# A change to a kernel

A Trainium2 kernel in raw Bass. Each change is traced through the code before it is run; then its result is given, and at the end why.

## The inputs

From the reference program:

~~~python
kernel_name = 'mk_adj_preln_d1_adj_128_6d1711'
_drawn_inputs = setup_inputs
def setup_inputs(seed: int = 0):
    np.random.seed(seed)
    _w = jnp.asarray
    def _rec_inputs():
        import jax
        import jax.numpy as jnp
        _gk = jax.random.key(seed)
        x = -9.806e-05 + 1 * jax.random.normal(jax.random.fold_in(_gk, 1), (8192, 128), jnp.float32)
        _w = (1.0 + jnp.arange(8192, dtype=jnp.float32)) ** -0.5
        _w = _w / _w.mean()
        _pij = jnp.clip(0.000488281 * _w[:, None] * _w[None, :], 0.0, 1.0)
        _a = jax.random.uniform(jax.random.fold_in(_gk, 2), (8192, 8192)) < _pij
        _a = jnp.logical_or(_a, jnp.eye(8192, dtype=bool))
        _af = _a.astype(jnp.float32)
        _af = _af * jax.random.uniform(jax.random.fold_in(_gk, 3), (8192, 8192), jnp.float32, 0.05, 1)
        adj = _af
        return x, adj
    x, adj = _rec_inputs()
    def _L0_gnn_setup():
        import jax, jax.numpy as jnp
        import numpy as np
        def _lap_mul(A, x):
            d = 1.0 / jnp.sqrt(jnp.sum(A, axis=-1))
            return d[:, None] * (A @ (d[:, None] * x))
        key = jax.random.key(seed)
        k1, k2, k3, k4, k5, k6 = jax.random.split(key, 6)
        N, D_IN, D_OUT = (4096, 128, 128)
        x = jax.random.normal(k1, (N, D_IN), dtype=jnp.float32)
        A = jax.random.uniform(k2, (N, N), dtype=jnp.float32)
        s1 = 1.0 / np.sqrt(D_IN)
        W1 = jax.random.uniform(k3, (D_IN, D_OUT), minval=-s1, maxval=s1, dtype=jnp.float32)
        b1 = jax.random.uniform(k4, (D_OUT,), minval=-s1, maxval=s1, dtype=jnp.float32)
        W2 = jax.random.uniform(k5, (D_IN, D_OUT), minval=-s1, maxval=s1, dtype=jnp.float32)
        b2 = jax.random.uniform(k6, (D_OUT,), minval=-s1, maxval=s1, dtype=jnp.float32)
        return {'x': x, 'A': A, 'W1': W1, 'b1': b1, 'W2': W2, 'b2': b2, 'sigma': 1, 'k': 4}
    _L0_gnn_all = _L0_gnn_setup()
    _L0_gnn_in = {k: v for k, v in _L0_gnn_all.items() if k in ('W1', 'b1', 'W2', 'b2', )}
    del _L0_gnn_all
    return {
        "x": x,
        "adj": adj,
        "L0_gnn_W1": _L0_gnn_in["W1"],
        "L0_gnn_b1": _L0_gnn_in["b1"],
        "L0_gnn_W2": _L0_gnn_in["W2"],
        "L0_gnn_b2": _L0_gnn_in["b2"],
    }
def setup_inputs(seed=0):
    import zlib
    import numpy as np
    out = dict(_drawn_inputs(seed))
    spreads = {}
    factors = {}
    for name, (base, spread) in spreads.items():
        noise = np.random.default_rng([zlib.crc32(name.encode()), seed]).standard_normal(out[name].shape)
        drawn = base * np.exp(spread * noise) if base else spread * noise
        out[name] = jnp.asarray(drawn.astype(out[name].dtype))
    for name, factor in factors.items():
        out[name] = (out[name] * factor).astype(out[name].dtype)
    return out
~~~

## The kernel

This version passes the check below. Parts that the changes do not touch are left out, as marked.

~~~python
from contextlib import ExitStack
import concourse.bass as bass
import concourse.mybir as mybir
import numpy as np
P = 128
N = 8192
D = 128
TILES = N // P
SLAB = 512
SLABS = N // SLAB
QT = SLAB // P
QUADS = TILES // QT
GROUPS = 8
SPG = SLABS // GROUPS
QPG = QUADS // GROUPS
PREPS = 4
# ... lines 17 to 19 left out
PARTS = 4
PART_QUADS = QUADS // PARTS
PART_TILES = TILES // PARTS
RING = 4
BLOCK = QT * SLAB
HALVES = 2
HALF = BLOCK // HALVES
# ... lines 27 to 38 stand in the diff
    AX = mybir.AxisListType
    ds = bass.ds
    x_tiles = x.rearrange("(t p) d -> p t d", p=P)
    out_tiles = out.rearrange("(t p) d -> p t d", p=P)
    hw2_tiles = hw2_table.rearrange("(t p) d -> p t d", p=P)
    w_tiles = w_table.rearrange("(t p) d -> p t d", p=P)
# ... lines 45 to 51 left out
    def mults_through(g, pos):
        return sum(mult for _, mult in order1(g)[:pos + 1])
    def mults_before(g):
        return sum(SPG * known(i) for i in range(g))
    MULTS1 = mults_before(GROUPS)
    READS1 = SLABS * QUADS
# ... lines 58 to 64 stand in the diff
    ADD_CREDIT = RING
    MULT_CREDIT = RING
    HALF_CREDIT = HALVES * RING
    TURN = 1
    ctx = ExitStack()
    with ctx:
        def sb(name, shape, dt=f32):
            return ctx.enter_context(nc.sbuf_tensor(name, shape, dt))
        def sem(name):
            return ctx.enter_context(nc.semaphore(name))
        place = [-(-nc.sbuf_base // 32) * 32]
        def room(nbytes):
            place[0] += nbytes
            return place[0] - nbytes
        def at(offset, name, shape, dt=f32):
            return nc.alloc_sbuf_tensor_at(name, shape, dt, offset=offset)
        def sb(name, shape, dt=f32):
            size = int(np.prod(shape[1:])) * {f32: 4, f32r: 4, u32: 4, bf16: 2}[dt]
            return at(room(-(-size // 32) * 32), name, shape, dt)
        r1 = room(4 * (N + PADT * P))
        xu = at(r1, "xu", [P, N])
        z_hi = at(r1, "z_hi", [P, N + PADT * P], f32r)
        w_hi = at(r1, "w_hi", [P, TILES, D], f32r)
# ... lines 88 to 95 left out
        z_lo = at(r2, "z_lo", [P, N + PADT * P], f32r)
        w_lo = at(r2, "w_lo", [P, TILES, D], f32r)
# ... lines 98 to 101 left out
        w_all = at(r3, "w_all", [P, TILES, D])
        r4 = room(4 * N)
        y_hi = at(r4, "y_hi", [P, TILES, D], f32r)
        row1 = at(r4, "row1", [P, N])
        gat = at(r4, "gat", [P, QT * TOPK * D])
        near = at(r4 + 8192, "near", [P, QT * D])
        oT = at(r4 + 10240, "oT", [P, SLAB])
# ... lines 109 to 119 stand in the diff
        d_row = at(r6 + 2048, "d_row", [P, SLAB])
        u_sum = at(r6 + 4096, "u_sum", [P, SLAB])
        z_slab = at(r6 + 6144, "z_slab", [P, SLAB])
        zsq = at(r6 + 8192, "zsq", [P, SLAB])
        rest = at(r6 + 10240, "rest", [P, SLAB])
        z2_hi = at(r6, "z2_hi", [P, 2, P], f32r)
        z2_lo = at(r6 + 1024, "z2_lo", [P, 2, P], f32r)
        v_all = at(r6 + 2048, "v_all", [P, PADT + TILES, TOPK])
        i_all = at(r6 + 3584, "i_all", [P, PADT + TILES, TOPK], u32)
        kern = at(r6 + 5120, "kern", [P, TILES, TOPK])
        gather_i = at(r6 + 6144, "gather_i", [P, QT * TOPK], u32)
        top_v = [at(r6 + 6272 + 32 * u, f"top_v{u}", [P, 8]) for u in range(2)]
        top_i = [at(r6 + 6336 + 32 * u, f"top_i{u}", [P, 8], u32) for u in range(2)]
        sq_mid = sb("sq_mid", [P, SLAB], bf16)
        ident = sb("ident", [P, P])
        ones = sb("ones", [P, P])
        neg_ones = sb("neg_ones", [P, P])
        part_rows = sb("part_rows", [P, P], bf16)
# ... lines 138 to 142 left out
        eps_dist = sb("eps_dist", [P, 1])
# ... lines 144 to 146 left out
        rowsum = sb("rowsum", [P, TILES])
        root = sb("root", [P, TILES])
        newton = sb("newton", [P, TILES])
        inverse = sb("inverse", [P, TILES])
        deg = sb("deg", [P, TILES])
        deg2 = sb("deg2", [P, TILES])
        near_sum = sb("near_sum", [P, TILES])
        nsq_col = sb("nsq_col", [P, TILES])
        sq_col = sb("sq_col", [P, TILES])
        assert place[0] <= nc.sbuf_usable_end
        xn = xu[:, :].rearrange("p (t d) -> p t d", d=D)
        psum = ctx.enter_context(nc.psum_tensor("psum", [P, 8 * SLAB], f32))
        def bank(i, n=1):
            return psum[:, i * SLAB:(i + n) * SLAB]
# ... lines 161 to 168 left out
        hi_made = sem("hi_made")
        lo_made = sem("lo_made")
        halves = sem("halves")
# ... lines 172 to 185 left out
        hw2_stored = sem("hw2_stored")
        hw2_loaded = sem("hw2_loaded")
        folded = sem("folded")
        rowsum_ps = sem("rowsum_ps")
        rowsum_saved = sem("rowsum_saved")
# ... lines 191 to 212 left out
        z2_made = sem("z2_made")
        score_ps = sem("score_ps")
        score_saved = sem("score_saved")
        clamped = sem("clamped")
        negated = sem("negated")
        max_found = sem("max_found")
        row_free = sem("row_free")
        top_saved = sem("top_saved")
        dist_made = sem("dist_made")
        kern_made = sem("kern_made")
        sum2_made = sem("sum2_made")
        root2_made = sem("root2_made")
        w_made = sem("w_made")
        w_hi_made = sem("w_hi_made")
        w_lo_made = sem("w_lo_made")
        w_stored = sem("w_stored")
        gather_i_made = sem("gather_i_made")
# ... lines 230 to 235 stand in the diff
        mix_step = sem("mix_step")
        outs_made = sem("outs_made")
        out_stored = sem("out_stored")
        waits_passed = sem("waits_passed")
        def wait_alone(eng, signal, value):
            eng.wait_ge(signal, value)
# ... lines 242 to 256 stand in the diff
            sp.dma_start(xn[:, 0:PREP_TILES, :], x_tiles[:, 0:PREP_TILES, :]).then_inc(x_loaded, 16)
            sp.dma_start(w12[:, 0, :], w1).then_inc(small_loaded, 16)
            sp.dma_start(w12[:, 1, :], w2).then_inc(small_loaded, 16)
            sp.dma_start(b1c[:, :], b1.rearrange("(p a) -> p a", a=1)).then_inc(small_loaded, 16)
            sp.wait_ge(row0_clear, 1)
            sp.dma_start(b2row[0:1, :], b2.rearrange("(a d) -> a d", a=1)).then_inc(small_loaded, 16)
            def load(slab, q, slot):
                sp.dma_start(ring[:, slot, :], at_blocks[slab, q, :, :]).then_inc(block_loaded[slot], 16)
# ... lines 265 to 280 left out
            def slot_free(this):
                wait_alone(sp, halves, this[0] * HALVES + (HALF_CREDIT - HALVES * (RING - 1)))
            sp.wait_ge(added, ADD_CREDIT + SLABS * ADDS)
            for k, (slab, q) in enumerate(blocks2):
                if k < RING:
                    sp.wait_ge(multiplied, MULT_CREDIT + MULTS1 - known(GROUPS - 1)
                               + mults_through(GROUPS - 1, k + QUADS - RING))
                else:
                    sp.wait_ge(halves, (k - RING + 1) * HALVES + HALF_CREDIT)
# ... lines 290 to 323 stand in the diff
                        store_out(slab - 2)
# ... lines 325 to 330 stand in the diff
            load_x(SLABS - 1)
            sp.wait_ge(outs_made, SLABS)
            store_out(SLABS - 1)
            sp.wait_ge(w_stored, 16 * PARTS)
            sp.wait_ge(out_stored, 16 * SLABS)
        @block.gpsimd
        def _(pool):
# ... lines 338 to 363 left out
            pool.wait_ge(z_made, SLABS)
            pool.wait_ge(sq_lo_made, SLABS)
            for u in range(2):
                nc.gpsimd.memset(top_v[u][:, :], 0.0).then_inc(tops_clear, 1)
                nc.gpsimd.memset(top_i[u][:, :], 0).then_inc(tops_clear, 1)
                for z2, z in ((z2_hi, z_hi), (z2_lo, z_lo)):
# ... lines 370 to 395 stand in the diff
                    pool.wait_ge(gathered, slab * (16 * GATHERS))
                    wait_alone(pool, near_made, slab * QT)
                nc.gpsimd.tensor_copy(gather_i[:, :],
                                      i_all[:, ds(slab * QT + PADT, QT), :].rearrange("p a k -> p (a k)")
                                      ).then_inc(gather_i_made, 1)
                wait_alone(pool, gather_i_made, slab + 1)
                for c in range(GATHERS):
                    nc.gpsimd.indirect_dma_start(
                        gat[:, c * D:(c + 1) * D], None, w_table[:, :],
                        bass.IndirectOffsetOnAxis(ap=gather_i[:, c:c + 1], axis=0)).then_inc(gathered, 16)
            gathers(0, True)
            with pool.Fori(1, SLABS) as slab:
                gathers(slab, False)
# ... lines 409 to 414 stand in the diff
            def root_of(slab):
                act.wait_ge(rowsum_ps, slab + (1 + TURN))
                nc.scalar.activation(root[:, 0:QT], row_ps[:, ds(slab * QT, QT)], ACT.Sqrt).then_inc(root_made, 1)
            def y_high(slab):
                wait_alone(act, y_made, slab + 1)
                nc.scalar.activation(y_hi[:, ds(slab * QT, QT), :], hw1[:, ds(slab * QT, QT), :],
                                     ACT.Copy).then_inc(y_hi_made, 1)
            def normalise(part):
                wait_alone(act, centred, part + 1)
# ... lines 424 to 426 left out
                nc.scalar.activation(std[:, :], var[:, :], ACT.Sqrt, bias=eps_ln[:, 0:1],
                                     scale=1.0 / D).then_inc(std_made, 1)
# ... lines 429 to 466 left out
            def high_parts(this):
                arrived(act, this)
                for hf in range(HALVES):
                    act.wait_ge(halves, this[0] * HALVES + (hf + HALF_CREDIT - HIGHS + 1))
                    nc.scalar.activation(a_hi[:, (HALVES * this[2] + hf) % HIGHS, :],
                                         ring[:, this[2], hf * HALF:(hf + 1) * HALF],
                                         ACT.Copy).then_inc(hi_made, 1)
# ... lines 474 to 487 left out
            for k in range(READS2 + 4):
# ... lines 489 to 496 left out
                if k - 1 in start2:
# ... lines 498 to 500 left out
                    if slab < SLABS:
                        if slab:
                            act.wait_ge(z_scaled, slab)
                        act.wait_ge(d_row_ps, slab + (1 + TURN))
# ... lines 505 to 546 stand in the diff
                    if pos == PART_QUADS + 1:
                        act.wait_ge(oT_ps, slab)
            last_pass(1, 1)
            with act.Fori(1, SLABS // 2) as pair:
# ... lines 551 to 554 left out
        def _(dve):
# ... lines 556 to 559 left out
            def step(ins):
                steps[0] += 1
                ins.then_inc(dve_step, 1)
                dve.wait_ge(dve_step, steps[0])
            def inverse_root(dst, src, rt, nt):
                step(nc.vector.reciprocal(dst, rt))
                step(nc.vector.tensor_tensor(nt, dst, dst, ALU.mult))
                step(nc.vector.tensor_tensor(nt, nt, src, ALU.mult))
                step(nc.vector.tensor_scalar(nt, nt, -0.5, 1.5, ALU.mult, ALU.add))
                step(nc.vector.tensor_tensor(dst, dst, nt, ALU.mult))
# ... lines 570 to 586 left out
            for g in range(GROUPS):
                prep = g * SPG < PREP_SLABS
                def sweep1(slab, first=False):
# ... lines 590 to 619 left out
                    nc.vector.tensor_tensor(half[:, :], acc[:, 0:BLOCK // 2], acc[:, BLOCK // 2:BLOCK],
                                            ALU.add).then_inc(folded, 1)
                    dve.wait_ge(folded, slab * 2 + (1 + TURN))
                    dve.wait_ge(rowsum_ps, slab + TURN)
                    nc.vector.tensor_tensor(colsum[:, :], half[:, 0:SLAB], half[:, SLAB:2 * SLAB],
                                            ALU.add).then_inc(folded, 1)
                if g == 0:
                    sweep1(0, True)
                with dve.Fori(max(SPG * g, 1), SPG * (g + 1)) as slab:
                    sweep1(slab)
            def low_parts(this):
                for hf in range(HALVES):
                    here = slice(hf * HALF, (hf + 1) * HALF)
                    dve.wait_ge(hi_made, this[0] * HALVES + (hf + 1))
                    nc.vector.tensor_tensor(ring_lo[:, this[2], here], ring[:, this[2], here],
                                            a_hi[:, (HALVES * this[2] + hf) % HIGHS, :].bitcast(f32),
                                            ALU.subtract).then_inc(lo_made, 1)
            def split_squares(slab):
                if slab:
                    dve.wait_ge(sq_lo_made, slab)
                dve.wait_ge(sq_hi_made, slab + 1)
                nc.vector.tensor_tensor(rest[:, :], bank(5), nsq[:, ds(slab * SLAB, SLAB)],
                                        ALU.subtract).then_inc(sq_rest, 1)
                dve.wait_ge(sq_mid_made, slab + 1)
                dve.wait_ge(sq_rest, slab + (1 + TURN))
                nc.vector.tensor_tensor(nsq[64:96, ds(slab * SLAB, SLAB)], rest[64:96, :], sq_mid[64:96, :],
                                        ALU.subtract).then_inc(sq_lo_made, 1)
# ... lines 647 to 671 left out
            for k in range(READS2 + 4):
# ... lines 673 to 679 left out
                if k == 2:
                    degrees(SLABS - 1)
                    nc.vector.tensor_copy(rowsum[:, :], row_ps).then_inc(rowsum_saved, 1)
# ... lines 683 to 685 left out
                    z_of(start2.index(k) - 1)
                if k - 1 in start2[1:]:
                    z_low(start2.index(k - 1) - 1)
# ... lines 689 to 714 stand in the diff
                rows_c = gat[:, c * TOPK * D:(c + 1) * TOPK * D]
                g3 = rows_c.rearrange("p (k d) -> p k d", d=D)
                weights = kern[:, ds(slab * QT + c, 1), :].rearrange("p t k -> p (t k)")
                nc.vector.tensor_tensor(g3, g3, weights.unsqueeze(2).to_broadcast([P, TOPK, D]),
                                        ALU.mult).then_inc(near_step, 1)
                wait_alone(dve, near_step, slab * QT + (c + 1))
                nc.vector.tensor_reduce(near[:, c * D:(c + 1) * D], rows_c.rearrange("p (k d) -> p d k", d=D),
                                        AX.X, ALU.add).then_inc(near_made, 1)
            def output(slab, stage):
                m3 = mix[:, :].rearrange("p (c d) -> p c d", d=D)
                if stage == 0:
                    dve.wait_ge(near_made, slab * QT + QT)
                    dve.wait_ge(oT_ps, slab + 1)
                    nc.vector.tensor_tensor(mix[:, :], bank(4), near[:, :], ALU.add).then_inc(mix_step, 1)
# ... lines 729 to 732 left out
                elif stage == 2:
                    dve.wait_ge(mix_step, slab * 3 + 2)
                    nc.vector.tensor_tensor(m3, m3, b2all[:, :].unsqueeze(1).to_broadcast([P, QT, D]),
                                            ALU.add).then_inc(mix_step, 1)
                else:
# ... lines 738 to 756 stand in the diff
                    if QUADS // 2 <= pos < QUADS // 2 + 4:
                        output(slab - 1, pos - QUADS // 2)
            last_pass(1)
            with dve.Fori(1, SLABS // 2) as pair:
# ... lines 761 to 767 left out
        def _(pe):
# ... lines 769 to 776 left out
            def prepare(b):
                pe.wait_ge(h_made, b + 1)
                for c in range(QT):
                    ins = nc.tensor.transpose(bank(4)[:, c * P:(c + 1) * P], hs[:, c, :], ident[:, :])
# ... lines 781 to 786 left out
            def product(dst, q, slot, first, last):
                for c in range(QT):
                    ins = nc.tensor.matmul(dst, hw1[:, q * QT + c, :], ring[:, slot, c * SLAB:(c + 1) * SLAB],
                                           start=first and c == 0, stop=last and c == QT - 1)
                ins.then_inc(multiplied, 1)
            for g in range(GROUPS):
                if g > 2:
                    pe.wait_ge(partial_saved, SPG * (g - 2))
                with pe.Fori(SPG * g, SPG * (g + 1)) as slab:
# ... lines 796 to 798 left out
                    dst = psum[:, ds((slab - SPG * g + SPG * (g % 2)) * SLAB, SLAB)]
# ... lines 800 to 804 left out
                    pe.wait_ge(folded, slab * 2 + (2 + TURN))
                    for c in range(QT):
                        ins = nc.tensor.matmul(row_ps[:, ds(slab * QT + c, 1)], colsum[:, c * P:(c + 1) * P],
                                               ones[:, 0:1], start=True, stop=True)
                    ins.then_inc(rowsum_ps, 1)
            def split_product(dst, v_hi, v_lo, q, this, first, last):
                for hf in range(HALVES):
                    turn = this[0] * HALVES + (hf + 1)
                    pe.wait_ge(hi_made, turn)
                    for c in range(QT // HALVES):
                        t = q * QT + hf * (QT // HALVES) + c
                        cols = a_hi[:, (HALVES * this[2] + hf) % HIGHS, c * SLAB:(c + 1) * SLAB]
                        nc.tensor.matmul(dst, v_hi[:, t, :], cols, start=first and hf == 0 and c == 0, stop=False)
                        nc.tensor.matmul(dst, v_lo[:, t, :], cols, start=False, stop=False)
                    pe.wait_ge(lo_made, turn)
                    for c in range(QT // HALVES):
                        t = q * QT + hf * (QT // HALVES) + c
                        i = hf * HALF + c * SLAB
                        ins = nc.tensor.matmul(dst, v_hi[:, t, :], ring_lo[:, this[2], i:i + SLAB], start=False,
                                               stop=last and hf == HALVES - 1 and c == QT // HALVES - 1)
                    ins.then_inc(halves, 1)
            def squares(slab):
# ... lines 827 to 829 left out
                for c in range(QT):
                    ins = nc.tensor.matmul(bank(6)[:, c:c + 1], zsq[:, c * P:(c + 1) * P], neg_ones[:, 0:1],
# ... lines 832 to 834 left out
            for k in range(READS2 + 2):
                if k < READS2:
# ... lines 837 to 842 left out
                    split_product(bank(slab % 4), y_hi, y_lo, q, split2(k), first, last)
                    if first:
                        pe.wait_ge(diag_made, slab + 1)
                        pe.wait_ge(d_row_made, slab + TURN)
# ... lines 847 to 884 stand in the diff
                    last_pass(pair * 2 + odd, odd)
            transposes(SLABS - 1)
def kernel(x, adj, L0_gnn_W1, L0_gnn_b1, L0_gnn_W2, L0_gnn_b2):
    import concourse.bacc as bacc
    from concourse.bass_utils import run_bass_kernel_spmd
    at = np.asarray(adj).T.reshape(QUADS, QT, P, SLABS, SLAB)
    at = np.ascontiguousarray(at.transpose(3, 0, 2, 1, 4)).reshape(SLABS, QUADS, P, BLOCK)
    arrays = {
        "x": np.ascontiguousarray(x), "at_blocks": at,
        "w1": np.ascontiguousarray(L0_gnn_W1), "b1": np.ascontiguousarray(L0_gnn_b1),
        "w2": np.ascontiguousarray(L0_gnn_W2), "b2": np.ascontiguousarray(L0_gnn_b2),
    }
    nc = bacc.Bacc("TRN2", target_bir_lowering=False, num_devices=1, dynamic_dma_scratch_size=8192)
    f32 = mybir.dt.float32
# ... lines 899 to 905 stand in the diff
~~~

## The check

Each version is built for the chip and then run in the instruction-level simulator with its race detector on. The run must end, and the outputs must be finite and agree with the reference within bounds. A version can fail by a data race, a semaphore race, a deadlock, NaN or inf, wrong values, a read of memory that it has not written, or a refusal by the build. The simulator fills memory that was never written with NaN and refuses most reads of bytes that still belong to an earlier tile.

## Change 1, to the kernel above

~~~diff
--- before.py
+++ after.py
@@ -27,12 +27,18 @@
 HIGHS = 4
 TOPK = 4
 PADT = 2
-QUARTER = 2048
-QUARTERS = N // QUARTER
+CHUNKS = (((4, False, True), (3, True, False), (4, False, True), (3, True, False), (2, False, False)),
+          ((3, True, True), (4, False, True), (3, True, False), (4, False, False), (2, True, False)))
+NCHUNKS = len(CHUNKS[0])
+CLAMPS = 2
+assert all(sum(c[0] for c in cs) == SLABS and sum(c[2] for c in cs) == CLAMPS for cs in CHUNKS)
+EARLY = PART_TILES + 4
+EARLY_SLABS = (TILES - EARLY) // QT
+LAST_QUADS = QUADS - PART_QUADS
 EPS_LN = 1e-5
 EPS_DIST = 1e-10
 SLOPE = 0.1
-def build(nc, x, at_blocks, w1, b1, w2, b2, out, w_table, hw2_table):
+def build(nc, x, at_blocks, w1, b1, w2, b2, out, w_table, hw2_table, partials):
     f32, f32r, bf16, u32 = mybir.dt.float32, mybir.dt.float32r, mybir.dt.bfloat16, mybir.dt.uint32
     ALU = mybir.AluOpType
     ACT = mybir.ActivationFunctionType
@@ -58,7 +64,8 @@
     blocks2 = [(slab, q) for slab in range(SLABS) for q in range(known(slab // SPG), QUADS)]
     start2 = [[b[0] for b in blocks2].index(slab) for slab in range(SLABS)] + [len(blocks2)]
     READS2 = len(blocks2)
-    assert READS1 % RING == 0 and READS2 % RING == 0
+    READS3 = SLABS * PART_QUADS
+    assert READS1 % RING == 0 and READS2 % RING == 0 and PART_QUADS == RING == QT
     ADDS = QUADS - 1
     GATHERS = QT * TOPK
     CONSTANTS = 12
@@ -109,11 +116,15 @@
         xs = at(r4 + 12288, "xs", [P, QT * D])
         mix = at(r4 + 14336, "mix", [P, QT * D])
         outs = at(r4 + 16384, "outs", [P, QT * D])
+        part_in = at(r4 + 18432, "part_in", [P, SLAB])
         rows = [row0, row1]
         r5 = room(4 * RING * BLOCK)
         ring = at(r5, "ring", [P, RING, BLOCK])
         ring_lo = at(r5, "ring_lo", [P, RING, BLOCK], f32r)
-        a_hi = sb("a_hi", [P, HIGHS, HALF], f32r)
+        ra = room(4 * HIGHS * HALF)
+        a_hi = at(ra, "a_hi", [P, HIGHS, HALF], f32r)
+        w_first = at(ra, "w_first", [P, PART_TILES, D])
+        part_out = at(ra + 8192, "part_out", [P, SLAB])
         nsq = sb("nsq", [P, N], bf16)
         r6 = room(6 * 4 * SLAB)
         diag = at(r6, "diag", [P, SLAB])
@@ -230,6 +241,9 @@
         gathered = sem("gathered")
         near_step = sem("near_step")
         near_made = sem("near_made")
+        part_saved = sem("part_saved")
+        part_stored = sem("part_stored")
+        part_loaded = sem("part_loaded")
         oT_made = sem("oT_made")
         oT_ps = sem("oT_ps")
         xs_loaded = sem("xs_loaded")
@@ -242,15 +256,28 @@
             eng.sem_inc(waits_passed, 1)
         def split2(k):
             return k, 16 * ((READS1 + k) // RING + 1), k % RING
+        def early(slab, pos):
+            return (slab * PART_QUADS + (READS2 + pos),
+                    slab * (16 * PART_QUADS // RING) + 16 * ((READS1 + READS2 + pos) // RING + 1), pos % RING)
         def split3(slab, pos):
-            return (slab * QUADS + (READS2 + pos),
-                    slab * (16 * QUADS // RING) + 16 * ((READS1 + READS2 + pos) // RING + 1), pos % RING)
+            return (slab * LAST_QUADS + (READS2 + READS3 + pos),
+                    slab * (16 * LAST_QUADS // RING) + 16 * ((READS1 + READS2 + READS3 + pos) // RING + 1),
+                    pos % RING)
         def arrived(eng, this):
             eng.wait_ge(block_loaded[this[2]], this[1])
         def arrived1(eng, slab, pos):
             eng.wait_ge(block_loaded[pos % RING], slab * (16 * QUADS // RING) + 16 * (pos // RING + 1))
         def products_done(eng, count):
             eng.wait_ge(halves, count * HALVES + HALF_CREDIT)
+        def each_tile(eng, tile):
+            with eng.Fori(0, PART_TILES // 2 + 1) as pair:
+                for u in range(2):
+                    tile(lambda k, c=0, u=u: pair * (2 * k) + (u * k + c), u)
+            for t in range(PART_TILES + 2, EARLY):
+                tile(lambda k, c=0, t=t: t * k + c, t % 2, single=t)
+            with eng.Fori(0, EARLY_SLABS) as slab:
+                for q in range(QT):
+                    tile(lambda k, c=0, q=q: slab * (QT * k) + ((EARLY + q) * k + c), q % 2, slab=slab, q=q)
         block = ctx.enter_context(nc.Block())
         @block.sync
         def _(sp):
@@ -290,34 +317,49 @@
                 load(slab, q, k % RING)
             def reload(slab, pos):
                 slot_free(split3(slab, pos))
-                load(slab, pos, pos % RING)
-            for pos in range(RING):
-                slot_free(split3(0, pos))
-                load(0, pos, pos)
-            sp.wait_ge(hw2_stored, 16 * PREPS)
-            sp.wait_ge(row_free, 2 + TILES - 1)
-            sp.dma_start(w_all[:, :, :], hw2_tiles).then_inc(hw2_loaded, 16)
+                load(slab, PART_QUADS + pos, pos % RING)
+            def load_early(slab):
+                for pos in range(PART_QUADS):
+                    slot_free(early(slab, pos))
+                    load(slab, pos, pos)
             def store_w(part):
                 sp.wait_ge(w_made, part + 1)
                 t = slice(part * PART_TILES, (part + 1) * PART_TILES)
-                sp.dma_start(w_tiles[:, t, :], w_all[:, t, :]).then_inc(w_stored, 16)
+                sp.dma_start(w_tiles[:, t, :], w_all[:, t, :] if part else w_first[:, :, :]).then_inc(w_stored, 16)
             def load_x(slab):
                 sp.dma_start(xs[:, :].rearrange("p (c d) -> p c d", d=D),
                              x_tiles[:, ds(slab * QT, QT), :]).then_inc(xs_loaded, 16)
             def store_out(slab):
                 sp.dma_start(out_tiles[:, ds(slab * QT, QT), :],
                              outs[:, :].rearrange("p (c d) -> p c d", d=D)).then_inc(out_stored, 16)
+            def load_part(slab):
+                sp.dma_start(part_in[:, :], partials[:, ds(slab * SLAB, SLAB)]).then_inc(part_loaded, 16)
+            load_early(0)
+            sp.wait_ge(hw2_stored, 16 * PREPS)
+            sp.dma_start(w_first[:, :, :], hw2_tiles[:, 0:PART_TILES, :]).then_inc(hw2_loaded, 16)
             store_w(0)
+            with sp.Fori(1, EARLY_SLABS + 2) as slab:
+                load_early(slab)
+            sp.wait_ge(row_free, 2 + TILES - 1)
+            sp.dma_start(w_all[:, PART_TILES:, :], hw2_tiles[:, PART_TILES:, :]).then_inc(hw2_loaded, 16)
+            with sp.Fori(EARLY_SLABS + 2, SLABS - 1) as slab:
+                load_early(slab)
             for part in range(1, PARTS):
                 store_w(part)
-                for pos in range(PART_QUADS * part, PART_QUADS * (part + 1)):
-                    reload(0, pos)
-            for pos in range(QUADS):
+            load_early(SLABS - 1)
+            for pos in range(LAST_QUADS):
+                reload(0, pos)
+            sp.wait_ge(part_stored, 16 * (SLABS + TURN))
+            load_part(0)
+            for pos in range(LAST_QUADS):
                 reload(1, pos)
-                if pos == QUADS // 4:
+                if pos == PART_QUADS:
                     load_x(0)
+                if pos == PART_QUADS + 3:
+                    sp.wait_ge(oT_ps, 1)
+                    load_part(1)
             with sp.Fori(2, SLABS) as slab:
-                for pos in range(QUADS):
+                for pos in range(LAST_QUADS):
                     reload(slab, pos)
                     if pos == PART_QUADS:
                         wait_alone(sp, outs_made, slab - 1)
@@ -325,6 +367,9 @@
                     if pos == PART_QUADS + 2:
                         wait_alone(sp, out_stored, (slab - 1) * 16)
                         load_x(slab - 1)
+                    if pos == PART_QUADS + 3:
+                        wait_alone(sp, oT_ps, slab)
+                        load_part(slab)
             sp.wait_ge(outs_made, SLABS - 1)
             store_out(SLABS - 2)
             sp.wait_ge(out_stored, 16 * (SLABS - 1))
@@ -370,26 +415,28 @@
                     zt = z[:, u * P:(u + 1) * P].bitcast(f32)
                     nc.gpsimd.tensor_tensor(z2[:, u, :], zt, zt, ALU.add).then_inc(z2_made, 1)
             pool.wait_ge(tops_clear, 4)
-            with pool.Fori(0, TILES // 2) as pair:
-                for u in range(2):
-                    wait_alone(pool, row_free, pair * 2 + (u + 1))
-                    nc.gpsimd.tensor_copy(v_all[:, ds(pair * 2 + u, 1), :].rearrange("p a k -> p (a k)"),
-                                          top_v[u][:, 0:TOPK])
-                    nc.gpsimd.tensor_copy(i_all[:, ds(pair * 2 + u, 1), :].rearrange("p a k -> p (a k)"),
-                                          top_i[u][:, 0:TOPK])
-                    for q in range(0, QUARTERS, 2):
-                        wait_alone(pool, score_saved, pair * (2 * QUARTERS) + (u * QUARTERS + q + 1 + 2))
-                        part = rows[u][:, q * QUARTER:(q + 1) * QUARTER]
+            def tile(at_tile, u, slab=None, q=None, single=None):
+                wait_alone(pool, row_free, at_tile(1, 1))
+                for kept, found in ((v_all, top_v), (i_all, top_i)):
+                    nc.gpsimd.tensor_copy(kept[:, ds(at_tile(1), 1), :].rearrange("p a k -> p (a k)"),
+                                          found[u][:, 0:TOPK]).then_inc(top_saved, 1)
+                start = 0
+                for i, (size, _, mine) in enumerate(CHUNKS[u]):
+                    if mine:
+                        wait_alone(pool, score_saved, at_tile(NCHUNKS, i + 1 + 2))
+                        part = rows[u][:, start * SLAB:(start + size) * SLAB]
                         nc.gpsimd.tensor_scalar(part, part, 0.0, None, ALU.min).then_inc(clamped, 1)
-                    wait_alone(pool, score_ps, pair * (2 * QUARTERS) + (u + 1) * QUARTERS)
-                    for z2, z in ((z2_hi, z_hi), (z2_lo, z_lo)):
-                        zt = z[:, ds(pair * (2 * P) + (u + 2) * P, P)].bitcast(f32)
-                        nc.gpsimd.tensor_tensor(z2[:, u, :], zt, zt, ALU.add).then_inc(z2_made, 1)
-            pool.wait_ge(row_free, TILES + 2)
+                    start += size
+                wait_alone(pool, score_ps, at_tile(NCHUNKS, NCHUNKS))
+                for z2, z in ((z2_hi, z_hi), (z2_lo, z_lo)):
+                    zt = z[:, ds(at_tile(P, 2 * P), P)].bitcast(f32)
+                    nc.gpsimd.tensor_tensor(z2[:, u, :], zt, zt, ALU.add).then_inc(z2_made, 1)
+            each_tile(pool, tile)
             for u in range(2):
+                pool.wait_ge(row_free, TILES + 1 + u)
                 nc.gpsimd.tensor_copy(v_all[:, TILES + u, :], top_v[u][:, 0:TOPK]).then_inc(top_saved, 1)
                 nc.gpsimd.tensor_copy(i_all[:, TILES + u, :], top_i[u][:, 0:TOPK]).then_inc(top_saved, 1)
-            pool.wait_ge(top_saved, 4)
+            pool.wait_ge(top_saved, 2 * (PADT + TILES))
             pool.wait_ge(w_stored, 16 * PARTS)
             def gathers(slab, first):
                 if not first:
@@ -409,6 +456,8 @@
         @block.scalar
         def _(act):
             act.sem_inc(d_row_made, TURN)
+            act.sem_inc(part_saved, TURN)
+            act.sem_inc(part_stored, 16 * TURN)
             act.wait_ge(const_made, CONSTANTS)
             act.wait_ge(b2_ps, 1)
             nc.scalar.activation(b2all[:, :], bank(4)[:, 0:D], ACT.Copy).then_inc(b2_made, 1)
@@ -505,42 +554,66 @@
                         nc.scalar.activation(d_row[:, :], bank(4), ACT.Copy).then_inc(d_row_made, 1)
             act.wait_ge(sq_lo_made, SLABS)
             act.sem_inc(score_saved, 2)
-            with act.Fori(0, TILES // 2) as pair:
-                for u in range(2):
-                    def negate(q):
-                        act.wait_ge(score_saved, pair * (2 * QUARTERS) + (u * QUARTERS + q + 1 + 2))
-                        part = rows[u][:, q * QUARTER:(q + 1) * QUARTER]
-                        nc.scalar.activation(part, part, ACT.Copy, scale=-1.0).then_inc(negated, 1)
-                    act.wait_ge(row_free, pair * 2 + (u + 1))
-                    for q in range(QUARTERS):
-                        wait_alone(act, score_ps, pair * (2 * QUARTERS) + (u * QUARTERS + q + 1))
-                        odd = q % 2
-                        nc.scalar.activation(rows[u][:, q * QUARTER:(q + 1) * QUARTER], bank(4 * odd, 4),
-                                             ACT.Relu if odd else ACT.Identity, scale=-1.0 if odd else 1.0,
-                                             bias=(sq_col if odd else nsq_col)[:, ds(pair * 2 + u, 1)]
-                                             ).then_inc(score_saved, 1)
-                        if q == 2:
-                            negate(1)
-                    negate(3)
-            act.wait_ge(top_saved, 4)
-            kv = kern[:, :, :].rearrange("p t k -> p (t k)")
-            nc.scalar.activation(kv, v_all[:, PADT:, :].rearrange("p t k -> p (t k)"), ACT.Sqrt,
-                                 bias=eps_dist[:, 0:1], scale=-1.0).then_inc(dist_made, 1)
-            act.wait_ge(dist_made, 1)
-            nc.scalar.activation(kv, kv, ACT.Exp, scale=-0.5).then_inc(kern_made, 1)
-            act.wait_ge(sum2_made, 1)
-            nc.scalar.activation(root[:, :], rowsum[:, :], ACT.Sqrt).then_inc(root2_made, 1)
-            for part in range(PARTS):
+            def similarities(t):
+                kv = kern[:, t, :].rearrange("p t k -> p (t k)")
+                nc.scalar.activation(kv, v_all[:, PADT + t.start:PADT + t.stop, :].rearrange("p t k -> p (t k)"),
+                                     ACT.Sqrt, bias=eps_dist[:, 0:1], scale=-1.0).then_inc(dist_made, 1)
+                act.wait_ge(dist_made, 1 + (t.start > 0))
+                nc.scalar.activation(kv, kv, ACT.Exp, scale=-0.5).then_inc(kern_made, 1)
+            def roots(t):
+                act.wait_ge(sum2_made, 1 + (t.start > 0))
+                nc.scalar.activation(root[:, t], rowsum[:, t], ACT.Sqrt).then_inc(root2_made, 1)
+            def save_part(slab, ps):
+                wait_alone(act, halves, slab * (PART_QUADS * HALVES)
+                           + ((READS2 + PART_QUADS) * HALVES + HALF_CREDIT))
+                wait_alone(act, part_stored, slab * 16 + 16 * TURN)
+                nc.scalar.activation(part_out[:, :], ps, ACT.Copy).then_inc(part_saved, 1)
+                wait_alone(act, part_saved, slab + (1 + TURN))
+                act.dma_start(partials[:, ds(slab * SLAB, SLAB)], part_out[:, :]).then_inc(part_stored, 16)
+            def tile(at_tile, u, slab=None, q=None, single=None):
+                def negate(i):
+                    act.wait_ge(score_saved, at_tile(NCHUNKS, i + 1 + 2))
+                    start = sum(c[0] for c in CHUNKS[u][:i])
+                    part = rows[u][:, start * SLAB:(start + CHUNKS[u][i][0]) * SLAB]
+                    nc.scalar.activation(part, part, ACT.Copy, scale=-1.0).then_inc(negated, 1)
+                if single == PART_TILES + 2:
+                    act.wait_ge(top_saved, 2 * (PADT + PART_TILES))
+                    similarities(slice(0, PART_TILES))
+                if single == PART_TILES + 3:
+                    roots(slice(0, PART_TILES))
+                act.wait_ge(row_free, at_tile(1, 1))
+                start = 0
+                for i, (size, upper, pools) in enumerate(CHUNKS[u]):
+                    wait_alone(act, score_ps, at_tile(NCHUNKS, i + 1))
+                    nc.scalar.activation(rows[u][:, start * SLAB:(start + size) * SLAB], bank(4 * upper, size),
+                                         ACT.Identity if pools else ACT.Relu, scale=1.0 if pools else -1.0,
+                                         bias=(nsq_col if pools else sq_col)[:, ds(at_tile(1), 1)]
+                                         ).then_inc(score_saved, 1)
+                    if i and not CHUNKS[u][i - 1][2]:
+                        negate(i - 1)
+                    start += size
+                negate(NCHUNKS - 1)
+                if q == QT - 1:
+                    save_part(slab, bank(7))
+            each_tile(act, tile)
+            act.wait_ge(top_saved, 2 * (PADT + TILES))
+            similarities(slice(PART_TILES, TILES))
+            roots(slice(PART_TILES, TILES))
+            for part in range(1, PARTS):
                 t = slice(part * PART_TILES, (part + 1) * PART_TILES)
                 act.wait_ge(w_made, part + 1)
                 nc.scalar.activation(w_hi[:, t, :], w_all[:, t, :], ACT.Copy).then_inc(w_hi_made, 1)
-                for pos in range(PART_QUADS * part, PART_QUADS * (part + 1)):
-                    high_parts(split3(0, pos))
+            with act.Fori(EARLY_SLABS, SLABS) as slab:
+                save_part(slab, psum[:, ds((slab - EARLY_SLABS + 3) * SLAB, SLAB)])
+            act.wait_ge(part_stored, 16 * (SLABS + TURN))
+            act.wait_ge(w_stored, 16)
+            for pos in range(LAST_QUADS):
+                high_parts(split3(0, pos))
             def out_to_sbuf(slab, odd):
-                products_done(act, slab * QUADS + (READS2 + QUADS))
+                products_done(act, slab * LAST_QUADS + (READS2 + READS3 + LAST_QUADS))
                 nc.scalar.activation(oT[:, :], bank(odd), ACT.Copy).then_inc(oT_made, 1)
             def last_pass(slab, odd):
-                for pos in range(QUADS):
+                for pos in range(LAST_QUADS):
                     high_parts(split3(slab, pos))
                     if pos == 1:
                         out_to_sbuf(slab - 1, 1 - odd)
@@ -689,26 +762,46 @@
             dve.wait_ge(sq_lo_made, SLABS)
             dve.wait_ge(tops_clear, 4)
             dve.sem_inc(row_free, 2)
-            with dve.Fori(0, TILES // 2) as pair:
-                for u in range(2):
-                    dve.wait_ge(negated, pair * QUARTERS + (u + 1) * (QUARTERS // 2))
-                    wait_alone(dve, clamped, pair * QUARTERS + (u + 1) * (QUARTERS // 2))
-                    nc.vector.max(top_v[u][:, :], rows[u][:, :]).then_inc(max_found, 1)
-                    wait_alone(dve, max_found, pair * 2 + (u + 1))
-                    nc.vector.max_index(top_i[u][:, :], top_v[u][:, :], rows[u][:, :]).then_inc(row_free, 1)
-            dve.wait_ge(kern_made, 1)
-            dve.wait_ge(rowsum_saved, 1)
-            step(nc.vector.tensor_reduce(near_sum[:, :], kern[:, :, :], AX.X, ALU.add))
-            nc.vector.tensor_tensor(rowsum[:, :], rowsum[:, :], near_sum[:, :], ALU.add).then_inc(sum2_made, 1)
-            dve.wait_ge(sum2_made, 1)
-            dve.wait_ge(root2_made, 1)
-            inverse_root(deg2[:, :], rowsum[:, :], root[:, :], newton[:, :])
-            dve.wait_ge(hw2_loaded, 16)
+            def degrees2(t):
+                dve.wait_ge(root2_made, 1 + (t.start > 0))
+                inverse_root(deg2[:, t], rowsum[:, t], root[:, t], newton[:, t])
+            def sums2(t):
+                dve.wait_ge(kern_made, 1 + (t.start > 0))
+                step(nc.vector.tensor_reduce(near_sum[:, t], kern[:, t, :], AX.X, ALU.add))
+                nc.vector.tensor_tensor(rowsum[:, t], rowsum[:, t], near_sum[:, t], ALU.add).then_inc(sum2_made, 1)
+                dve.wait_ge(sum2_made, 1 + (t.start > 0))
+            def tile(at_tile, u, slab=None, q=None, single=None):
+                if single == PART_TILES + 2:
+                    dve.wait_ge(rowsum_saved, 1)
+                    sums2(slice(0, PART_TILES))
+                if single == PART_TILES + 3:
+                    degrees2(slice(0, PART_TILES))
+                    dve.wait_ge(hw2_loaded, 16)
+                    scale_w(0)
+                dve.wait_ge(negated, at_tile(NCHUNKS - CLAMPS, NCHUNKS - CLAMPS))
+                wait_alone(dve, clamped, at_tile(CLAMPS, CLAMPS))
+                nc.vector.max(top_v[u][:, :], rows[u][:, :]).then_inc(max_found, 1)
+                wait_alone(dve, max_found, at_tile(1, 1))
+                nc.vector.max_index(top_i[u][:, :], top_v[u][:, :], rows[u][:, :]).then_inc(row_free, 1)
             def scale_w(part):
                 t = slice(part * PART_TILES, (part + 1) * PART_TILES)
-                nc.vector.tensor_tensor(w_all[:, t, :], w_all[:, t, :],
-                                        deg2[:, t].unsqueeze(2).to_broadcast([P, PART_TILES, D]),
+                w = w_all[:, t, :] if part else w_first[:, :, :]
+                nc.vector.tensor_tensor(w, w, deg2[:, t].unsqueeze(2).to_broadcast([P, PART_TILES, D]),
                                         ALU.mult).then_inc(w_made, 1)
+            def low_w(part):
+                t = slice(part * PART_TILES, (part + 1) * PART_TILES)
+                dve.wait_ge(w_hi_made, part)
+                nc.vector.tensor_tensor(w_lo[:, t, :], w_all[:, t, :], w_hi[:, t, :].bitcast(f32),
+                                        ALU.subtract).then_inc(w_lo_made, 1)
+            each_tile(dve, tile)
+            sums2(slice(PART_TILES, TILES))
+            degrees2(slice(PART_TILES, TILES))
+            dve.wait_ge(hw2_loaded, 32)
+            for part in range(1, PARTS):
+                scale_w(part)
+                if part > 1:
+                    low_w(part - 1)
+            low_w(PARTS - 1)
             def neighbour(slab, c):
                 if c == 0:
                     dve.wait_ge(gathered, slab * (16 * GATHERS) + 16 * GATHERS)
@@ -738,19 +831,10 @@
                     dve.wait_ge(mix_step, slab * 3 + 3)
                     dve.wait_ge(xs_loaded, slab * 16 + 16)
                     nc.vector.tensor_tensor(outs[:, :], mix[:, :], xs[:, :], ALU.add).then_inc(outs_made, 1)
-            scale_w(0)
-            scale_w(1)
-            for part in range(PARTS):
-                t = slice(part * PART_TILES, (part + 1) * PART_TILES)
-                dve.wait_ge(w_hi_made, part + 1)
-                nc.vector.tensor_tensor(w_lo[:, t, :], w_all[:, t, :], w_hi[:, t, :].bitcast(f32),
-                                        ALU.subtract).then_inc(w_lo_made, 1)
-                for pos in range(PART_QUADS * part, PART_QUADS * (part + 1)):
-                    low_parts(split3(0, pos))
-                if part + 2 < PARTS:
-                    scale_w(part + 2)
+            for pos in range(LAST_QUADS):
+                low_parts(split3(0, pos))
             def last_pass(slab):
-                for pos in range(QUADS):
+                for pos in range(LAST_QUADS):
                     low_parts(split3(slab, pos))
                     if 2 <= pos < 2 + QT:
                         neighbour(slab - 1, pos - 2)
@@ -847,38 +931,60 @@
                         nc.tensor.matmul(bank(4), ones[:, :], diag[:, :], start=True, stop=True).then_inc(d_row_ps, 1)
                 if k - 1 in start2[1:]:
                     squares(start2.index(k - 1) - 1)
-            with pe.Fori(0, TILES // 2) as pair:
-                for u in range(2):
-                    pe.wait_ge(z2_made, pair * 4 + (u + 1) * 2)
-                    for q in range(QUARTERS):
-                        pe.wait_ge(score_saved, pair * (2 * QUARTERS) + (u * QUARTERS + q + 1))
-                        cols = [slice(j, j + SLAB) for j in range(q * QUARTER, (q + 1) * QUARTER, SLAB)]
-                        for c, j in enumerate(cols):
-                            nc.tensor.matmul(bank(4 * (q % 2) + c), z2_hi[:, u, :], z_hi[:, j], start=True, stop=False)
-                            nc.tensor.matmul(bank(4 * (q % 2) + c), z2_hi[:, u, :], z_lo[:, j], start=False, stop=False)
-                        for c, j in enumerate(cols):
-                            nc.tensor.matmul(bank(4 * (q % 2) + c), z2_lo[:, u, :], z_hi[:, j], start=False, stop=False)
-                        for c, j in enumerate(cols):
-                            ins = nc.tensor.matmul(bank(4 * (q % 2) + c), part_rows[:, :],
-                                                   nsq[:, j], start=False, stop=True)
-                        ins.then_inc(score_ps, 1)
+            def early_product(dst, slab, q):
+                this = early(slab, q)
+                arrived(pe, this)
+                for c in range(QT):
+                    ins = nc.tensor.matmul(dst, w_first[:, q * QT + c, :], ring[:, this[2], c * SLAB:(c + 1) * SLAB],
+                                           start=q == 0 and c == 0, stop=q == PART_QUADS - 1 and c == QT - 1)
+                ins.then_inc(halves, HALVES)
+            def tile(at_tile, u, slab=None, q=None, single=None):
+                pe.wait_ge(z2_made, at_tile(2, 2))
+                start = 0
+                for i, (size, upper, _) in enumerate(CHUNKS[u]):
+                    if i == 3 and slab is not None:
+                        if q == 0:
+                            pe.wait_ge(part_saved, slab + TURN)
+                        early_product(bank(7), slab, q)
+                    pe.wait_ge(score_saved, at_tile(NCHUNKS, i + 1))
+                    cols = [slice((start + c) * SLAB, (start + c + 1) * SLAB) for c in range(size)]
+                    for c, j in enumerate(cols):
+                        nc.tensor.matmul(bank(4 * upper + c), z2_hi[:, u, :], z_hi[:, j], start=True, stop=False)
+                        nc.tensor.matmul(bank(4 * upper + c), z2_hi[:, u, :], z_lo[:, j], start=False, stop=False)
+                    for c, j in enumerate(cols):
+                        nc.tensor.matmul(bank(4 * upper + c), z2_lo[:, u, :], z_hi[:, j], start=False, stop=False)
+                    for c, j in enumerate(cols):
+                        ins = nc.tensor.matmul(bank(4 * upper + c), part_rows[:, :],
+                                               nsq[:, j], start=False, stop=True)
+                    ins.then_inc(score_ps, 1)
+                    start += size
+                if single == EARLY - 1:
+                    pe.wait_ge(w_made, 1)
+            each_tile(pe, tile)
+            pe.wait_ge(score_saved, 2 + TILES * NCHUNKS)
+            pe.wait_ge(part_saved, EARLY_SLABS + TURN)
+            with pe.Fori(EARLY_SLABS, SLABS) as slab:
+                for q in range(PART_QUADS):
+                    early_product(psum[:, ds((slab - EARLY_SLABS + 3) * SLAB, SLAB)], slab, q)
             def transposes(slab, first=False):
                 pe.wait_ge(oT_made, slab + 1)
                 if not first:
                     pe.wait_ge(outs_made, slab)
+                pe.wait_ge(part_loaded, slab * 16 + 16)
                 for c in range(QT):
-                    ins = nc.tensor.transpose(bank(4)[:, c * P:(c + 1) * P], oT[:, c * P:(c + 1) * P], ident[:, :])
+                    here = slice(c * P, (c + 1) * P)
+                    nc.tensor.matmul(bank(4)[:, here], oT[:, here], ident[:, :], start=True, stop=False)
+                    ins = nc.tensor.matmul(bank(4)[:, here], part_in[:, here], ident[:, :], start=False, stop=True)
                 ins.then_inc(oT_ps, 1)
             def last_pass(slab, odd, first=False):
-                for pos in range(QUADS):
-                    split_product(bank(odd), w_hi, w_lo, pos, split3(slab, pos), pos == 0, pos == QUADS - 1)
+                for pos in range(LAST_QUADS):
+                    split_product(bank(odd), w_hi, w_lo, PART_QUADS + pos, split3(slab, pos), pos == 0,
+                                  pos == LAST_QUADS - 1)
                     if pos == PART_QUADS - 1:
                         transposes(slab - 1, first)
-            pe.wait_ge(score_saved, 2 + TILES * QUARTERS)
-            for pos in range(QUADS):
-                if pos % PART_QUADS == 0:
-                    pe.wait_ge(w_lo_made, pos // PART_QUADS + 1)
-                split_product(bank(0), w_hi, w_lo, pos, split3(0, pos), pos == 0, pos == QUADS - 1)
+            pe.wait_ge(w_lo_made, PARTS - 1)
+            for pos in range(LAST_QUADS):
+                split_product(bank(0), w_hi, w_lo, PART_QUADS + pos, split3(0, pos), pos == 0, pos == LAST_QUADS - 1)
             last_pass(1, 1, True)
             with pe.Fori(1, SLABS // 2) as pair:
                 for odd in range(2):
@@ -899,7 +1005,8 @@
     aps = {k: nc.dram_tensor(k, list(a.shape), f32, kind="ExternalInput").ap() for k, a in arrays.items()}
     out = nc.dram_tensor("out", [N, D], f32, kind="ExternalOutput").ap()
     w_table = nc.dram_tensor("w_table", [N, D], f32, kind="Internal").ap()
+    partials = nc.dram_tensor("partials", [P, N], f32, kind="Internal").ap()
     hw2_table = nc.dram_tensor("hw2_table", [N, D], f32, kind="Internal").ap()
-    build(nc, **aps, out=out, w_table=w_table, hw2_table=hw2_table)
+    build(nc, **aps, out=out, w_table=w_table, hw2_table=hw2_table, partials=partials)
     r = run_bass_kernel_spmd(nc, [arrays], core_ids=[0])
     return r.results[0]["out"]
~~~

### Trace

1. Hunks in order.
- Constants: `CHUNKS`, `NCHUNKS`=5, `CLAMPS`=2, `EARLY`=20, `EARLY_SLABS`=11, `LAST_QUADS`=12, plus a `partials` argument.
- `READS3`=64.
- SBUF: `part_in` in r4; `w_first` and `part_out` over `a_hi`.
- Semaphores `part_saved`, `part_stored`, `part_loaded`.
- `early`, a renumbered `split3`, and `each_tile`.
- SP: early loads, a split `hw2_tiles` load, `load_part`.
- Pool: tile loop, `top_saved` per tile.
- ACT: credits, split similarities and roots, `save_part`, 12-quad last pass.
- DVE: split sums, `scale_w(0)` at tile 19, `low_w`.
- PE: chunked scores, `early_product` in bank 7 then banks 3 to 7, `transposes` as two matmuls.
- Host: DRAM `partials`.

2. Does `each_tile` visit every tile once? The pair loop runs 9 trips, giving tiles 0 to 17; singles are 18 and 19; 11 slabs of 4 give 20 to 63. `EARLY` is even, so q%2 matches parity. All 64 are covered.

3. Do chunks collide in PSUM? For u=0 the banks are 0-3, 4-6, 0-3, 4-6, 0-1; for u=1 they are 4-6, 0-3, 4-6, 0-3, 4-5. Lower and upper alternate, across the tile edge too. Global chunk n waits `score_saved` n+1 with a credit of 2, so chunk n-2 has been copied out. Bank 7 is in no chunk.

4. Are negate and clamp counts right? u=0 has pool chunks 0 and 2 and negates 1, 3, 4; u=1 has pool chunks 0 and 1 and negates 2, 3, 4. That is 2 clamps and 3 negates per tile, matching `at_tile(CLAMPS, CLAMPS)` and `at_tile(NCHUNKS - CLAMPS, NCHUNKS - CLAMPS)`.

5. Can the tile 18 and 19 insertions lock? ACT at 18 waits `top_saved` 36, which Pool reaches at tile 17 after row 15 is free. DVE at 18 waits `kern_made` 1, which ACT gives before its scores of 18. At 19 ACT makes roots after `sum2_made` 1, then DVE scales `w_first`, and PE waits `w_made` 1 at the end of 19. No cycle appears here.

6. Is `w_first` loaded over live `a_hi`? `load_early(0)` at pos 3 waits `halves` ≥ (READS2+3)·2+2 = READS2·2+8. With the credit of 8 that means all READS2 products are complete, so the last `a_hi` reader is done. The size is 8192 bytes and `part_out` begins at 8192, inside the 16384-byte region.

7. Early products: slab 0, q=0 waits `part_saved` ≥ 1, met by the credit. q=0 to 3 add into bank 7 with `start` only at q=0, c=0. `ins.then_inc(halves, HALVES)` counts two per block. ACT then waits `halves` ≥ (READS2+4)·2+8, which is exact. For slab 10 the value is 40 blocks more. The trailing loop puts slabs 11 to 15 in banks 3 to 7 after `score_saved` 322 and `part_saved` 12, so bank 7 has been read. SP loads slabs 1 to 12 without needing `row_free`, and slab 15 after `store_w(3)`, whose DVE and ACT work precedes ACT's trailing saves. The early phase ends.

8. `act.wait_ge(w_stored, 16)` guards `a_hi` against the store that reads `w_first`. By then SP has issued `store_w(1)` to `store_w(3)`, because slab 15's load follows them on SP and `part_stored` for slab 15 precedes this wait. All four stores increment the same semaphore. The Trainium skill's page on DMA: Bandwidth & Descriptors says that two DMAs in flight on one semaphore can fill a count with the later one's partial completions. Nothing printed waits for store 0 alone before store 1 is issued. This is a possible semaphore race.

9. The same page's rules say that a DMA semaphore must be 0 at its first DMA use. `act.sem_inc(part_stored, 16 * TURN)` raises it to 16 before the first store. Whether anything checks that is not shown, so no outcome rests on it.

10. Does the last pass keep its counters in step? `split3(0, 0)` now returns `READS2 + READS3 + pos`, so this[0] = READS2+64. Its users:
- SP: `slot_free` waits on `halves`.
- ACT: `high_parts` waits on `halves`, and increments `hi_made` once per half.
- DVE: `low_parts` has `dve.wait_ge(hi_made, this[0] * HALVES + (hf + 1))`, then increments `lo_made`.
- PE: `split_product` waits `hi_made` and `lo_made` at `this[0] * HALVES + (hf + 1)`.

11. `halves` gets 128 from the 64 early blocks, so SP and ACT proceed. What raises `hi_made` by 128? The early blocks go straight from `ring` to the matmul with `w_first` in fp32: `early_product` waits only `arrived` and increments only `halves`. No `high_parts` call is made for `early(...)`, and no line of the diff adds a `sem_inc` on `hi_made` or `lo_made`.

12. Could an unseen old line supply it? Before the change, blocks were numbered 0 to READS2-1 and then READS2+pos, each raising `hi_made` by 2. The wait `this[0]*2+hf+1` was then exactly the half being made. A hidden credit of 128 would have let DVE read `a_hi` before ACT wrote it in the passing version. So there is none.

13. Values at the stop: `hi_made` is 2·READS2 after sweep two. ACT in the last pass, pos 0, hf 0 waits `halves` ≥ (READS2+64)·2+5; the value is (READS2+64)·2+8, so it passes. hf 1 needs +6, pos 1 needs +7 and +8: four halves pass. pos 2 hf 0 needs +9 and stops, since PE has not advanced. `hi_made` stands at 2·READS2+4.

14. DVE at `low_parts(split3(0, 0))` wants 2·READS2+129 and stops. PE, having passed `w_lo_made` 3, waits at the same 2·READS2+129. Only ACT raises `hi_made`, and ACT waits on `halves`, which only PE raises. All three stand still on every schedule. SP stops at `reload(0, 4)`, and Pool, after its first gathers, waits `near_made`.

15. Remaining places: `part_in` is loaded after all saves, hence after row1 is finished. `transposes` accumulates oT and part_in per closed column group in bank 4, with the second matmul of each pair directly after the first. `load_part(slab)` follows `oT_ps` ≥ slab, so the previous use is over. These look right but are not reached.

16. Weighing: the `w_stored` wait in step 8 is a possible race that is met shortly before. The circular wait through `hi_made`, 128 counts short because `READS3` was added to `split3`, is certain on every schedule. The forecast is that the run hangs at the start of the last pass, with the semaphore race as the next likeliest report.

Verdict before the run: it deadlocks (chance of passing: 3 in 100).

### Result

The version deadlocked.

~~~text
DeadlockException: Deadlock detected!
simulate(): machine quiescent with 54 timeline(s) still parked — deadlock:
  core 0 I-12415: parked on SemWait { wait: SyncWait { sync_type: semaphore, id: 110, ant_name: Some("hi_made"), wait_mode: sem_ge_imm, wait_value: Some(417), wait_reg: None }, receive_overhead_ns: 29 }
  core 0 I-1243
~~~

## Trying a fix

Steps 10 to 14 found this fault. The cut message shows a wait for `hi_made` at 417 and breaks off before naming its engine; 2·READS2+129 = 417 fits READS2 = 144. `hi_made` and `lo_made` each lack 128. Step 8's partial wait on `w_stored` is replaced too.

~~~diff
--- before.py
+++ after.py
@@ -607,5 +607,6 @@
                 save_part(slab, psum[:, ds((slab - EARLY_SLABS + 3) * SLAB, SLAB)])
             act.wait_ge(part_stored, 16 * (SLABS + TURN))
-            act.wait_ge(w_stored, 16)
+            act.wait_ge(w_stored, 16 * PARTS)
+            act.sem_inc(hi_made, READS3 * HALVES)
             for pos in range(LAST_QUADS):
                 high_parts(split3(0, pos))
@@ -832,4 +833,5 @@
                     dve.wait_ge(xs_loaded, slab * 16 + 16)
                     nc.vector.tensor_tensor(outs[:, :], mix[:, :], xs[:, :], ALU.add).then_inc(outs_made, 1)
+            dve.sem_inc(lo_made, READS3 * HALVES)
             for pos in range(LAST_QUADS):
                 low_parts(split3(0, pos))
~~~

Each credit lifts its count from 288 to 416, so the first half still has to supply the 417th. Every sweep-two wait precedes the credits through products, scores and row copies, so no older wait is released early. The wait for all four stores cannot lock, since they precede slab 15's load. The last pass now runs for the first time and may hide a race or a wrong value; its traced counts and bank uses agree. Chance of passing: 83 in 100.

The patched version passed the check.

The run confirms that both credits together let the last pass finish with right values; it was not run on a chip. The patch cures the deadlock. The longer `w_stored` wait takes away step 8's doubt, since it counts all four stores. Step 9's credit on `part_stored` remains.

## Why change 1 failed

The rule comes from the code: a wait may demand only what some instruction increments. Before the change, the blocks of `split2` and `split3` ran on in one numbering and all went through `high_parts` and `low_parts`, so one index could serve `halves`, `hi_made` and `lo_made`. A chip would hang too (not run): the waits are the program's own, and the Trainium skill's page on debugging hangs lists unsatisfiable semaphore waits as a cause.

The trace in hindsight. The forecast was right. Steps 10 to 14 decided it and hold. Step 12 rested on left-out lines but argued from the passing version's counting; the result bears it out, since with a hidden credit of 128 `hi_made` would have reached 420 and the wait for 417 would have passed. Step 8's partial wait on `w_stored` is replaced in the patched version by one for all four stores; the failing run reported only the deadlock. Step 9's credit on `part_stored` remains in the patched version, without complaint from the check. Step 7's exact `halves` values are left as they were by the repair.

To carry over. When a change sends some blocks past one stage of a pipeline, take each semaphore that a shared block index feeds and count whether the skipped blocks still raise it; here `halves` was raised and `hi_made` was not.
